# A change to a kernel

A Trainium2 kernel in raw Bass. Each change is traced through the code before it is run; then its result is given, and at the end why.

## The inputs

From the reference program:

~~~python
kernel_name = 'mk_prb_d2_jaxref_r8_184e05'
~~~

The reference program's inputs, by name, type and shape:

~~~text
L0_attn_h_t: float32 [8, 1024, 128]
L0_attn_W_DQ: float32 [128, 32]
L0_attn_b_DQ: float32 [32]
L0_attn_W_UQ: float32 [32, 1024]
L0_attn_b_UQ: float32 [1024]
L0_attn_W_DKV: float32 [128, 32]
L0_attn_b_DKV: float32 [32]
L0_attn_W_UK: float32 [32, 1024]
L0_attn_b_UK: float32 [1024]
L0_attn_W_UV: float32 [32, 1024]
L0_attn_b_UV: float32 [1024]
L0_attn_W_QR: float32 [32, 256]
L0_attn_b_QR: float32 [256]
L0_attn_W_KR: float32 [128, 32]
L0_attn_b_KR: float32 [32]
L0_attn_W_O: float32 [1024, 128]
L0_attn_b_O: float32 [128]
L0_ffn_router_w: float32 [8, 128]
L0_ffn_w_gate: float32 [8, 256, 128]
L0_ffn_w_up: float32 [8, 256, 128]
L0_ffn_w_down: float32 [8, 128, 256]
L1_attn_qkv_w: float32 [384, 128]
L1_attn_qkv_b: float32 [384]
L1_attn_proj_w: float32 [128, 128]
L1_attn_proj_b: float32 [128]
L1_ffn_router_weight: float32 [8, 128]
L1_ffn_router_bias: float32 [8]
L1_ffn_gate_up_proj: float32 [8, 512, 128]
L1_ffn_gate_up_proj_bias: float32 [8, 512]
L1_ffn_down_proj: float32 [8, 128, 256]
L1_ffn_down_proj_bias: float32 [8, 128]
~~~

## The kernel

This version passes the check below. Parts that the changes do not touch are left out, as marked.

~~~python
from contextlib import ExitStack
import numpy as np
import concourse.bass as bass
from concourse import mybir
F32 = mybir.dt.float32
F32R = mybir.dt.float32r
ALU = mybir.AluOpType
ACT = mybir.ActivationFunctionType
X = mybir.AxisListType.X
P = 128
BATCH = 8
SEQ = 1024
NT = SEQ // P
D = 128
BANK = 512
HALVES = SEQ // BANK
HQ = P // 2
STRIPS = slice(0, HQ), slice(HQ, P)
LN_EPS = 1e-5
H0, DK, DC, DR = 8, 128, 32, 32
KD = DC + DR
SCALE = 1.0 / float(np.sqrt(DK + DR))
QUAD = P // DC
QUADS = H0 // QUAD
GROUPS = QUADS * NT
TILES = GROUPS * QUAD
T_LAG = 2
QUERY_LEAD = 1
QUAD_STEPS = QUERY_LEAD + NT * QUAD
TAIL_STEPS = 8
PERIOD = QUAD_STEPS + TAIL_STEPS
INV_LAG = 1
VALUES_LAG = 3
SCALES_LAG = 6
SCALED_LAG = 7
OUTPUT_STEPS = (PERIOD + QUAD_STEPS + 1, PERIOD + QUAD_STEPS + 3, PERIOD + QUAD_STEPS + 7)
OUTPUT_TILES = (range(0, 4), range(4, NT - 1), range(NT - 1, NT))
EARLY_APPLY = range(0, 3)
LATE_APPLY = range(3, NT - 1)
PLACES_STEP = QUERY_LEAD + QUAD - 1 + SCALED_LAG
PLACES_STEPS = 8
ROUTER_EXP_STEPS = (6, 14)
COMBINE_STEP = PERIOD + 16
NORM_STATS = 8
NORM_VAR = 13
NORM_APPLY = 17
NEXT_STEP = PERIOD + QUAD_STEPS + 2
NEXT_TOKENS_STEP = PERIOD + QUAD_STEPS + 6
NEXT_KEYS = 29
H1, D1 = 16, 8
EPS1 = 1e-6
E, F = 8, 256
FH = F // P
UNITS = E * FH * HALVES
JITTER2 = 0.02
TOP_K = 4
ALPHA, LIMIT = 1.702, 7.0
MINUS_INF = -3.0e38
EARLY_UNITS = 4
FLOW_SIGMOID = 2
SIGMOID_UNIT = 3
FLOW_SUMS = 4
FLOW_WEIGHTS = (4, 5, 6, 7, 8, 9)
FLOW_BIAS = 22
FLOW_SUMS2 = 12
FLOW_CONSERVED = (11, 12, 13, 14)
FLOW_ALLOC = 15
FLOW_VALUES = 16
FLOW_KV = 20
FLOW_OUT = 22
FLOW_HEADS = 25
FLOW_PROJ = 28
DOWN_LAG = 4
DVE_STEPS = 61
DVE_STEPS_BEFORE = 2
GATE_SLOTS = 4
UNITS_EACH = FH * HALVES
CHUNKS = E * FH
CHUNK_SLOTS = 4
CHUNK = 2 * 2 * P
BLOCKS = (2 * SEQ + E * (P - 1)) // P
ROWS = BLOCKS * P
BLOCK_GROUPS = -(-BLOCKS // 4)
TRANSPOSE_LAG = 2
BLOCK_DOWN_LAG = 4
GATHERS = 4
LATE_BLOCK = 9
PREP_FIRST = 1 + NT + BLOCKS
def group_blocks(q):
    return range(4 * q, min(4 * q + 4, BLOCKS))
def tile_of(w):
    quad, s = divmod(w, PERIOD)
    if not 0 <= quad < QUADS or not QUERY_LEAD <= s < QUAD_STEPS:
        return None
    return quad * NT * QUAD + s - QUERY_LEAD
def heads_of(w):
    quad, s = divmod(w, PERIOD)
    if not 0 <= quad < QUADS or s > 2:
        return ()
    return [(quad * QUAD, quad * QUAD + 1), (quad * QUAD + 2,), (quad * QUAD + 3,)][s]
def group_at(w, lag):
    t = tile_of(w - lag)
    return t // QUAD if t is not None and t % QUAD == QUAD - 1 else None
class Signal:
    def __init__(self, sem, per, start):
        self.sem, self.per, self.start = sem, per, start
    def at(self, b, k):
        return k if b is None else b.times(self.per) + (self.start + k)
class Sequence:
    def __init__(self, index):
        self.index = index
    def times(self, n):
        return self.index * n
def two_layer_kernel(nc, ins, out):
    with ExitStack() as ctx:
        def sb(name, shape, dt=F32):
            return ctx.enter_context(nc.sbuf_tensor(name, shape, dt))
        def signal(name, per=0, start=0):
            return Signal(ctx.enter_context(nc.semaphore(name)), per, start)
        x_in = sb("x_in", [P, NT, D])
        x_mid = sb("x_mid", [P, NT, D])
        xT_first = sb("xT_first", [P, SEQ])
        stats = sb("stats", [P, NT, 6])
        mean_var = sb("mean_var", [P, NT, 2])
        var_eps = sb("var_eps", [P, NT])
        rstd = sb("rstd", [P, NT])
        spare = sb("spare", [P, 2])
        minus_half = sb("minus_half", [P, NT])
        keys = sb("keys", [P, 2, BANK], F32R)
        q_parts = sb("q_parts", [P, QUAD, 2, SEQ], F32R)
        probs = sb("probs", [P, 3, SEQ])
        probsT = sb("probsT", [P, 2 * QUAD, SEQ])
        latent = sb("latent", [P, NT, DC])
        neg_max = sb("neg_max", [P, 4])
        row_sum = sb("row_sum", [P, 2, QUAD])
        inv_sum = sb("inv_sum", [P, 2, QUAD])
        out_room = sb("out_room", [P, BANK])
        scale_sb = out_room[:, 0:2 * P].rearrange("p (a b) -> p a b", a=2)
        o_latent = sb("o_latent", [P, QUADS, NT, P])
        q_flat = q_parts[:, :, :, :].rearrange("p a b c -> p (a b c)")
        x_high, x_low = q_flat[:, 4 * SEQ:5 * SEQ], q_flat[:, 5 * SEQ:6 * SEQ]
        w_split = sb("w_split", [P, CHUNK_SLOTS, 2, 2 * P], F32R)
        w_parts = nc.dram_tensor("w_parts", (CHUNKS, P, CHUNK), F32, kind="Internal").ap()
# ... lines 144 to 153 left out
        def heads(x):
            return x.rearrange("p n (h d) -> p n h d", d=D1)
        def per_head(x):
            return x.rearrange("p (n h) -> p n h", n=NT).unsqueeze(3).to_broadcast([P, NT, H1, D1])
# ... lines 158 to 173 left out
        gate_rows = nc.dram_tensor("gate_rows", (E, SEQ), F32, kind="Internal").ap()
# ... lines 175 to 189 left out
        x_norm = [x_norm_first[:, :, :], probs[:, 2, :].rearrange("p (n d) -> p n d", d=D)]
# ... lines 191 to 199 left out
        before = sb("before", [P, P])
# ... lines 201 to 203 left out
        x_rows = nc.dram_tensor("x_rows", (ROWS, D), F32, kind="Internal").ap()
        y_rows = nc.dram_tensor("y_rows", (ROWS, D), F32, kind="Internal").ap()
# ... lines 206 to 211 left out
        earlier = sb("earlier", [P, E, E])
# ... lines 213 to 234 left out
        def prep(parts, *shape):
            n = int(np.prod(shape))
            v = room[0:parts, take[0]:take[0] + n]
            take[0] += n
            return v.rearrange("p (a b) -> p a b", a=shape[0]) if len(shape) > 1 else v
        uq_T = prep(P, H0, DC + 1)
        uk_T = prep(P, H0, DC)
        uv_T = prep(P, H0, DC)
        wo_heads = prep(P, H0, D)
        b_uv = prep(P, H0)
        dq_T = prep(DC, D)
        b_dq1 = prep(DC + 1, 1)
        q_rope = prep(DC + 1, H0, DR)
        absorbed = prep(DC + 1, H0, P)
        b_o_in = prep(P, D)
        ps = ctx.enter_context(nc.psum_tensor("ps", [P, 8, BANK], F32))
        def turn_bank(t, c):
            return 4 + (2 * t + c) % 3
        def half_turned(t, c):
            return ps[:, turn_bank(t, c), :].rearrange("p (k q) -> p k q", k=NT)
        def half_of(t, c):
            return probsT[:, t % (2 * QUAD), :].rearrange("p (k q) -> p k q", k=NT)[:, :, c * HQ:(c + 1) * HQ]
        def banks(a, n=2):
            return ps[:, a:a + n, :].rearrange("p a b -> p (a b)")
        early_in = signal("early_in")
        late_in = signal("late_in")
        pool_consts = signal("pool_consts")
        prep_mm = signal("prep_mm")
        prep_sb = signal("prep_sb")
        prep_act = signal("prep_act")
        x_loaded = signal("x_loaded", 16, start=16)
        x_taken = signal("x_taken", 1)
        y_stored = signal("y_stored", 16, start=1)
        dve_step = signal("dve_step", DVE_STEPS, start=DVE_STEPS_BEFORE)
        var_ready = signal("var_ready", 3, start=1)
        rstd_ready = signal("rstd_ready", 3, start=1)
        norm_ready = signal("norm_ready", 2 * NT, start=NT)
        normT_ready = signal("normT_ready", 4, start=2)
        xT_ready = signal("xT_ready", 4, start=2)
        k_proj = signal("k_proj", 1, start=1)
        keys_high = signal("keys_high", 2, start=2)
        keys_ready = signal("keys_ready", 2, start=2)
        latent_mm = signal("latent_mm", 1, start=1)
        latent_ready = signal("latent_ready", 1, start=1)
        logits_taken = signal("logits_taken", 1, start=1)
        q_proj = signal("q_proj", H0)
        q_high = signal("q_high", H0)
        q_ready = signal("q_ready", H0)
        scores_ready = signal("scores_ready", TILES)
        max_ready = signal("max_ready", TILES)
        exp_done = signal("exp_done", TILES)
        pT_low = signal("pT_low", TILES)
# ... lines 287 to 379 left out
        EARLY = 16 * (len(early) + len(early_rows))
        LATE = 16 * (len(late) + len(late_rows))
        block = ctx.enter_context(nc.Block())
        @block.sync
        def _(sp):
# ... lines 385 to 406 left out
            def load_chunk(f):
                f %= CHUNKS
                sp.dma_start(w_split[:, f % CHUNK_SLOTS, :, :].rearrange("p h c -> p (h c)").bitcast(F32), w_parts[f, :, :]
                             ).then_inc(w_loaded[f % CHUNK_SLOTS].sem, 16)
            for f in range(CHUNK_SLOTS):
                load_chunk(f)
            for index in range(BATCH):
                b = Sequence(index)
                sp.wait_ge(norm_ready.sem, norm_ready.at(b, 0))
                sp.wait_ge(x_taken.sem, x_taken.at(b, 1))
                sp.dma_start(x_in[:, :, :], ins["x"][bass.ds((index + 1) % BATCH, 1), :, :].rearrange("a (n p) d -> p (a n) d", p=P)
# ... lines 418 to 429 left out
                def load_row(e):
                    if e >= GATE_SLOTS:
                        sp.wait_ge(h_ready.sem, h_ready.at(b, (e - GATE_SLOTS + 1) * UNITS_EACH))
                    sp.dma_start(gate_bc[:, e % GATE_SLOTS, :], gate_rows[e, :].partition_broadcast(P)
                                 ).then_inc(rows_ready[e % GATE_SLOTS].sem, 16)
# ... lines 435 to 446 left out
        def _(pool):
# ... lines 448 to 451 left out
            nc.gpsimd.memset(earlier[:, :, :], 1.0).then_inc(pool_consts.sem, 1)
            pool.wait_ge(pool_consts.sem, 5)
            nc.gpsimd.affine_select(out=ident[:, :], in_=ident[:, :], compare_op=ALU.not_equal, fill=1.0, base=0,
                                    pattern=[[-1, P]], channel_multiplier=1).then_inc(pool_consts.sem, 1)
            nc.gpsimd.affine_select(out=same_head[:, :, :], in_=same_head[:, :, :], compare_op=ALU.is_ge, fill=0.0,
                                    base=0, pattern=[[-D1, H1], [0, D1]], channel_multiplier=1
                                    ).then_inc(pool_consts.sem, 1)
            pool.wait_ge(pool_consts.sem, 7)
            nc.gpsimd.affine_select(out=same_head[:, :, :], in_=same_head[:, :, :], compare_op=ALU.is_ge, fill=0.0,
                                    base=D1 - 1, pattern=[[D1, H1], [0, D1]], channel_multiplier=-1
# ... lines 462 to 465 left out
            nc.gpsimd.memset(before[:, :], 1.0).then_inc(pool_consts.sem, 1)
            pool.wait_ge(pool_consts.sem, 10)
            nc.gpsimd.affine_select(out=before[:, :], in_=before[:, :], compare_op=ALU.is_ge, fill=0.0, base=-1,
                                    pattern=[[1, P]], channel_multiplier=-1).then_inc(pool_consts.sem, 1)
            nc.gpsimd.memset(probs[:, :, :], 0.0).then_inc(rows_zeroed.sem, 1)
            def inverse_deviation(b, k, tiles=slice(0, NT)):
                pool.wait_ge(var_ready.sem, var_ready.at(b, k))
                nc.gpsimd.tensor_tensor(rstd[:, tiles], var_eps[:, tiles], minus_half[:, tiles], ALU.pow
                                        ).then_inc(rstd_ready.sem, 1)
            inverse_deviation(None, 1)
            pool.wait_ge(prep_sb.sem, PREP_FIRST + H0 + 4)
            for index in range(BATCH):
                b = Sequence(index)
                pool.wait_ge(y_stored.sem, y_stored.at(b, 0))
                pool.wait_ge(x_loaded.sem, x_loaded.at(b, 0))
                nc.gpsimd.tensor_tensor(x_mid[:, :, :], x_in[:, :, :],
                                        b_o[:, :].unsqueeze(1).to_broadcast([P, NT, D]), ALU.add
                                        ).then_inc(x_taken.sem, 1)
                pool.wait_ge(pos_ready.sem, pos_ready.at(b, 1))
                nc.gpsimd.tensor_tensor(pool_spare[:, 0:1], minus_half[:, 0:1], minus_half[:, 0:1], ALU.mult)
                for k in range(2):
                    for n in range(NT):
                        nc.gpsimd.indirect_dma_start(
                            out=x_rows[:, :], out_offset=bass.IndirectOffsetOnAxis(pos_i[:, k * NT + n:k * NT + n + 1], 0),
                            in_=x_norm[0][:, n, :], in_offset=None).then_inc(scattered.sem, 16)
                inverse_deviation(b, 1)
                pool.wait_ge(ys_stored.sem, ys_stored.at(b, 16 * BLOCK_GROUPS))
                nc.gpsimd.tensor_tensor(pool_spare[:, 1:2], minus_half[:, 0:1], minus_half[:, 0:1], ALU.mult)
                for n in range(NT):
# ... lines 495 to 501 left out
                for u in range(UNITS):
                    e, c = u // (FH * HALVES), u % HALVES
                    if u % UNITS_EACH == 0:
                        slot, use = e % GATE_SLOTS, e // GATE_SLOTS
                        pool.wait_ge(rows_ready[slot].sem, rows_ready[slot].at(b, 16 * (use + 1)))
                    pool.wait_ge(gu_done.sem, gu_done.at(b, u + 1))
                    if u >= 5:
                        pool.wait_ge(down_done.sem, down_done.at(b, u - 4))
                    nc.gpsimd.tensor_tensor(ffn_h[u % 5], ffn_gu[:, u % 3, :],
                                            gate_bc[:, e % GATE_SLOTS, c * BANK:(c + 1) * BANK], ALU.mult
                                            ).then_inc(h_ready.sem, 1)
                    if u == FLOW_WEIGHTS[4]:
                        pool.wait_ge(inv_flow_ready.sem, inv_flow_ready.at(b, 1))
                        nc.gpsimd.tensor_tensor(heads(weighted[:, :, D:2 * D]), heads(flow_k),
                                                per_head(inv_flow[:, 1, :]), ALU.mult).then_inc(weighted_k.sem, 1)
                    if u == FLOW_BIAS:
                        if index == 0:
                            pool.wait_ge(late_in.sem, LATE)
                        pool.wait_ge(norm_ready.sem, norm_ready.at(b, 2 * NT))
                        nc.gpsimd.tensor_tensor(x_mid[:, :, :], x_mid[:, :, :],
                                                b_proj[:, :].unsqueeze(1).to_broadcast([P, NT, D]), ALU.add
                                                ).then_inc(bias_added.sem, 1)
                    if u == FLOW_VALUES:
                        pool.wait_ge(flow_act.sem, flow_act.at(b, 2))
                        nc.gpsimd.tensor_tensor(heads(v_comp), heads(flow_v), per_head(source_exp), ALU.mult
                                                ).then_inc(v_ready.sem, 1)
        @block.scalar
        def _(act):
            def copy_xT(b, l, before, bank):
                for c in range(2):
                    act.wait_ge(normT_ready.sem, normT_ready.at(b, before + c + 1))
                    nc.scalar.copy(xT[l][:, c * BANK:(c + 1) * BANK], ps[:, bank + c, :]).then_inc(xT_ready.sem, 1)
            def router_exp(b, k):
                act.wait_ge(shift_ready.sem, shift_ready.at(b, k + 1))
                src = r_c if k == 1 else r_a
                nc.scalar.activation(r_exp[:, k % 2, :, :], src[:, :, :], ACT.Exp).then_inc(r_exp_done.sem, 1)
            def copy_gatesT(b):
                act.wait_ge(gateT_mm.sem, gateT_mm.at(b, 1))
                nc.scalar.copy(gate_wT, banks(4)[0:E, :]).then_inc(gateT_ready.sem, 1)
            def experts_out(b):
                for c in range(HALVES):
                    act.wait_ge(down_done.sem, down_done.at(b, UNITS))
                    nc.scalar.copy(y_T[:, c * BANK:(c + 1) * BANK], ps[:, 4 + c, :]).then_inc(yT_ready.sem, 1)
            def make_keys_high(b):
                act.wait_ge(k_proj.sem, k_proj.at(b, 1))
                for c, rows in enumerate(STRIPS):
                    nc.scalar.activation(keys[rows, 0, :], ps[rows, 6 + c, :], ACT.Identity, bias=b_k[rows, :]
                                         ).then_inc(keys_high.sem, 1)
            copy_xT(None, 0, 0, 6)
# ... lines 551 to 559 left out
            for index in range(BATCH):
                b = Sequence(index)
                def query_high(h):
                    act.wait_ge(q_proj.sem, q_proj.at(b, h + 1))
                    nc.scalar.activation(q_parts[:, h % QUAD, 0, :], banks(2 * (h % QUAD)), ACT.Identity,
                                         bias=b_q[:, h:h + 1]).then_inc(q_high.sem, 1)
                def split_high():
                    act.wait_ge(xT_ready.sem, xT_ready.at(b, 4))
                    nc.scalar.copy(x_high, xT[1]).then_inc(x_high_ready.sem, 1)
                def attention_step(w):
                    t = tile_of(w - T_LAG)
                    if t is not None:
                        if t >= 2 * QUAD:
                            act.wait_ge(u_ready.sem, u_ready.at(b, t // QUAD - 1))
                        if index == 0 and t == QUAD:
                            act.wait_ge(parts_stored[0].sem, 16)
                        act.wait_ge(pT_low.sem, pT_low.at(b, t + 1))
                        nc.scalar.copy(half_of(t, 0), half_turned(t, 0)).then_inc(low_copied.sem, 1)
                    g = group_at(w, SCALES_LAG)
                    if g is not None:
                        if g >= 2:
                            act.wait_ge(u_scaled.sem, u_scaled.at(b, g - 1))
                        act.wait_ge(u_ready.sem, u_ready.at(b, g + 1))
                        nc.scalar.copy(scale_sb[:, g % 2, :], ps[:, 7, P:2 * P]).then_inc(scale_ready.sem, 1)
                    for h in heads_of(w):
                        query_high(h)
                    t = tile_of(w)
                    if t is not None:
                        if t >= 3:
                            act.wait_ge(pT_high.sem, pT_high.at(b, t - 2))
                        g = t // QUAD
                        if g >= 2 and t % QUAD == 0:
                            act.wait_ge(inv_ready.sem, inv_ready.at(b, g - 1))
                        if index == 0 and t == 0:
                            act.wait_ge(rows_zeroed.sem, 17)
                        act.wait_ge(max_ready.sem, max_ready.at(b, t + 1))
                        nc.scalar.activation(probs[:, t % 3, :], banks(2 * (t % 2)), ACT.Exp,
                                             bias=neg_max[:, t % 4:t % 4 + 1],
                                             accum_out=row_sum[:, g % 2, t % QUAD:t % QUAD + 1]
                                             ).then_inc(exp_done.sem, 1)
                    if w in ROUTER_EXP_STEPS:
                        router_exp(b, ROUTER_EXP_STEPS.index(w))
                    if w == NEXT_STEP:
                        copy_xT(b, 0, 0, 2)
                for w in range(QUAD_STEPS + T_LAG):
                    attention_step(w)
                def tokens_high(q):
                    n = len(group_blocks(q)) * P
                    act.wait_ge(xsT_mm.sem, xsT_mm.at(b, q + 1))
                    nc.scalar.copy(xs_parts[0][:, 4 * P * q:4 * P * q + n], ps[:, 2, 0:n]).then_inc(xs_high_ready.sem, 1)
                tokens_high(0)
                for j in range(BLOCKS + BLOCK_DOWN_LAG):
                    if QUAD_STEPS + T_LAG + j < PERIOD:
                        attention_step(QUAD_STEPS + T_LAG + j)
                    if j < BLOCKS:
# ... lines 615 to 620 left out
                    i = j - TRANSPOSE_LAG
                    if 0 <= i < BLOCKS:
                        if i >= 4:
                            act.wait_ge(ys_mm.sem, ys_mm.at(b, i // 4))
                        act.wait_ge(hT_mm.sem, hT_mm.at(b, i + 1))
                        nc.scalar.copy(block_hT[i % 3], ps[:, 3 + i % 2, 0:F]).then_inc(hT_copied.sem, 1)
                    if j % 4 == 1 and j // 4 + 1 < BLOCK_GROUPS:
                        tokens_high(j // 4 + 1)
                    if index == 0 and j == LATE_BLOCK:
                        act.wait_ge(late_in.sem, LATE)
                        nc.scalar.mul(w_down[1][:, :, :], w_down[1][:, :, :], 1.0 / ALPHA).then_inc(prep_act.sem, 1)
                for w in range(PERIOD, 2 * PERIOD):
                    if w == PERIOD + QUERY_LEAD:
                        act.wait_ge(ys_stored.sem, ys_stored.at(b, 16 * BLOCK_GROUPS))
                    attention_step(w)
                copy_xT(b, 1, 2, 4)
                split_high()
                router_exp(b, 2)
                if index == 0:
                    act.wait_ge(limits_ready.sem, 3)
                for u in range(UNITS):
                    act.wait_ge(gu_ready.sem, gu_ready.at(b, u + 1))
                    nc.scalar.activation(ffn_g[:, u % 3, :], ps[:, u % 2, :], ACT.Relu, scale=-1.0,
                                         bias=room_of_gate[:, u // HALVES:u // HALVES + 1]).then_inc(gate_lim.sem, 1)
                    if u == 0:
                        copy_gatesT(b)
                    if u == SIGMOID_UNIT:
                        act.wait_ge(z_ready.sem, z_ready.at(b, NT))
                        nc.scalar.activation(qkv[:, :, 0:2 * D], qkv[:, :, 0:2 * D], ACT.Tanh, scale=0.5
                                             ).then_inc(sig_tanh.sem, 1)
                    act.wait_ge(gate_lim.sem, gate_lim.at(b, u + 1))
                    if u >= 3:
                        act.wait_ge(gu_done.sem, gu_done.at(b, u - 2))
                    nc.scalar.activation(ffn_s[:, u % 3, :], ffn_g[:, u % 3, :], ACT.Silu, scale=-ALPHA,
                                         bias=silu_bias[:, 0:1]
                                         ).then_inc(silu_done.sem, 1)
                    if u in (FLOW_SUMS2, FLOW_SUMS2 + 1):
# ... lines 658 to 660 left out
                    if u == FLOW_ALLOC:
                        act.wait_ge(conserved_ready.sem, conserved_ready.at(b, 1))
                        nc.scalar.activation(sink_alloc, conserved[:, 0, :], ACT.Tanh, scale=0.5
                                             ).then_inc(flow_act.sem, 1)
                        nc.scalar.activation(source_exp, conserved[:, 1, :], ACT.Exp).then_inc(flow_act.sem, 1)
# ... lines 666 to 674 left out
        def _(dve):
# ... lines 676 to 682 left out
            def link(ins, aggregates_next=False):
                count[0] += 1
                ins.then_inc(dve_step.sem, 1)
                dve.wait_ge(dve_step.sem, dve_step.at(b, count[0]))
                if aggregates_next:
                    nc.vector.memset(spare[:, 0:1], 0.0)
            def norm_stats(x, tiles):
                for n in tiles:
                    last = nc.vector.bn_stats(stats[:, n, :], x[:, n, :])
                return last
            def norm_variance(first=0, end=NT):
                for n in range(first, end):
                    last = nc.vector.bn_aggr(mean_var[:, n, :], stats[:, n, :])
                link(last)
                nc.vector.tensor_scalar(var_eps[:, first:end], mean_var[:, first:end, 1], LN_EPS, None, ALU.add
                                        ).then_inc(var_ready.sem, 1)
            def norm_apply(l, x, tiles):
                for n in tiles:
                    nc.vector.tensor_scalar(x_norm[l][:, n, :], x[:, n, :], mean_var[:, n, 0:1], rstd[:, n:n + 1],
                                            ALU.subtract, ALU.mult).then_inc(norm_ready.sem, 1)
            def make_keys():
                for c, rows in enumerate(STRIPS):
                    dve.wait_ge(keys_high.sem, keys_high.at(b, c + 1))
                    nc.vector.scalar_tensor_tensor(keys[rows, 1, :], ps[rows, 6 + c, :], b_k[rows, :],
                                                   keys[rows, 0, :].bitcast(F32), ALU.add, ALU.subtract
                                                   ).then_inc(keys_ready.sem, 1)
            def take_latents(b, bank):
                dve.wait_ge(latent_mm.sem, latent_mm.at(b, 1))
                both = ps[:, bank, 0:NT * (DC + E)].rearrange("p (n c) -> p n c", n=NT)
                nc.vector.tensor_copy(logits_first[:, :, :], both[:, :, DC:DC + E]).then_inc(logits_taken.sem, 1)
                nc.vector.tensor_tensor(latent[:, :, :], both[:, :, 0:DC],
                                        b_dkv[:, :].unsqueeze(1).to_broadcast([P, NT, DC]), ALU.add
                                        ).then_inc(latent_ready.sem, 1)
# ... lines 716 to 718 left out
            norm_variance()
            dve.wait_ge(rstd_ready.sem, 1)
            norm_apply(0, x_in, range(NT))
            assert count[0] == DVE_STEPS_BEFORE, count[0]
# ... lines 723 to 752 left out
            for index in range(BATCH):
                b, count[0] = Sequence(index), 0
                def wide(v):
                    return v.unsqueeze(2).to_broadcast([P, NT, E])
# ... lines 757 to 866 left out
                def experts_add(b):
                    for c in range(2):
                        dve.wait_ge(y_mm.sem, y_mm.at(b, c + 1))
                        nc.vector.tensor_tensor(
                            x_mid[:, 4 * c:4 * c + 4, :], x_mid[:, 4 * c:4 * c + 4, :],
                            ps[:, 6 + c, :].rearrange("p (n d) -> p n d", d=D), ALU.add).then_inc(y_added.sem, 1)
                route, place = route_two(), places()
                def split_low():
                    dve.wait_ge(x_high_ready.sem, x_high_ready.at(b, 1))
                    nc.vector.tensor_tensor(x_low, xT[1], x_high.bitcast(F32), ALU.subtract
                                            ).then_inc(x_low_ready.sem, 1)
                def attention_step(w):
# ... lines 879 to 892 left out
                    for h in heads_of(w):
                        dve.wait_ge(q_high.sem, q_high.at(b, h + 1))
                        nc.vector.scalar_tensor_tensor(
                            q_parts[:, h % QUAD, 1, :], banks(2 * (h % QUAD)), b_q[:, h:h + 1],
                            q_parts[:, h % QUAD, 0, :].bitcast(F32), ALU.add, ALU.subtract).then_inc(q_ready.sem, 1)
                        if h == 0 and index > 0:
                            experts_add(Sequence(index - 1))
# ... lines 900 to 914 left out
                    if COMBINE_STEP <= w < COMBINE_STEP + 2 * NT:
# ... lines 916 to 920 left out
                        else:
                            dve.wait_ge(combined.sem, combined.at(b, 2 * n + 1))
                        nc.vector.scalar_tensor_tensor(x_mid[:, n, :], y_pair[:, choice, n, :],
                                                       (r_s1, r_s2)[choice][:, n:n + 1], x_mid[:, n, :],
                                                       ALU.mult, ALU.add).then_inc(combined.sem, 1)
                    g = group_at(w, INV_LAG)
# ... lines 927 to 931 left out
                    if w - 1 in OUTPUT_STEPS:
                        c = OUTPUT_STEPS.index(w - 1)
                        if c == 0:
                            dve.wait_ge(combined.sem, combined.at(b, 2 * NT))
                        dve.wait_ge(o_ready.sem, o_ready.at(b, c + 1))
                        tiles = OUTPUT_TILES[c]
                        first, end = tiles[0], tiles[-1] + 1
                        nc.vector.tensor_tensor(x_mid[:, first:end, :], x_mid[:, first:end, :],
                                                banks(0)[:, first * P:end * P].rearrange("p (n d) -> p n d", d=D), ALU.add
                                                ).then_inc(o_added.sem, 1)
                        dve.wait_ge(o_added.sem, o_added.at(b, c + 1))
                        last = norm_stats(x_mid, tiles)
                        if c >= 1:
                            link(last, aggregates_next=True)
                        if c == 1:
                            norm_variance(0, NT - 1)
                        if c == 2:
                            norm_variance(NT - 1, NT)
                            norm_apply(1, x_mid, LATE_APPLY)
                    if w == 2 * PERIOD - 1:
                        dve.wait_ge(rstd_ready.sem, rstd_ready.at(b, 2))
                        norm_apply(1, x_mid, EARLY_APPLY)
                for w in range(QUAD_STEPS + T_LAG):
                    attention_step(w)
                def tokens_low(q):
                    n = len(group_blocks(q)) * P
                    dve.wait_ge(xs_high_ready.sem, xs_high_ready.at(b, q + 1))
                    nc.vector.tensor_tensor(xs_parts[1][:, 4 * P * q:4 * P * q + n], ps[:, 2, 0:n],
                                            xs_parts[0][:, 4 * P * q:4 * P * q + n].bitcast(F32), ALU.subtract
                                            ).then_inc(xs_low_ready.sem, 1)
                def outputs(q):
                    part = group_blocks(q)
                    dve.wait_ge(ys_mm.sem, ys_mm.at(b, q + 1))
                    nc.vector.tensor_copy(ys[:, part[0]:part[-1] + 1, :].rearrange("p j d -> p (j d)"),
                                          ps[:, 5 + q % 2, 0:len(part) * D]).then_inc(ys_ready.sem, 1)
                assert next(route, "end") == "end" and next(place, "end") == "end"
                for j in range(BLOCKS + BLOCK_DOWN_LAG + 1):
                    if QUAD_STEPS + T_LAG + j < PERIOD:
                        attention_step(QUAD_STEPS + T_LAG + j)
                    if j == 0:
# ... lines 972 to 1000 left out
                    if NORM_APPLY <= j < NORM_APPLY + NT // 2:
                        k = j - NORM_APPLY
                        if k == 0:
                            dve.wait_ge(scattered.sem, scattered.at(b, 16 * 2 * NT))
                            dve.wait_ge(rstd_ready.sem, rstd_ready.at(b, 1))
                        norm_apply(0, x_in, (2 * k, 2 * k + 1))
                for w in range(PERIOD, 2 * PERIOD + 1):
                    attention_step(w)
                dve.wait_ge(rstd_ready.sem, rstd_ready.at(b, 3))
                norm_apply(1, x_mid, range(NT - 1, NT))
                def limits(u):
                    f = u // HALVES
                    dve.wait_ge(gu_ready.sem, gu_ready.at(b, u + 1))
                    if u >= 3:
                        dve.wait_ge(gu_done.sem, gu_done.at(b, u - 2))
                    nc.vector.tensor_scalar(ffn_u[u % 3], ps[:, 2 + u % 2, :], b_up[:, f:f + 1], 1.0 + LIMIT,
                                            ALU.add, ALU.min).then_inc(up_lim.sem, 1)
                def biased(n):
                    dve.wait_ge(qkv_mm.sem, qkv_mm.at(b, n + 1))
                    nc.vector.tensor_tensor(qkv[:, n, :], ps[:, 6 + n % 2, 0:3 * D], b_qkv[:, :], ALU.add
                                            ).then_inc(z_ready.sem, 1)
                def product(u):
                    dve.wait_ge(up_lim.sem, up_lim.at(b, u + 1))
                    dve.wait_ge(silu_done.sem, silu_done.at(b, u + 1))
                    if u >= 3:
                        dve.wait_ge(h_ready.sem, h_ready.at(b, u - 2))
                    nc.vector.scalar_tensor_tensor(ffn_gu[:, u % 3, :], ffn_u[u % 3], 1.0 - LIMIT,
                                                   ffn_s[:, u % 3, :], ALU.max, ALU.mult).then_inc(gu_done.sem, 1)
# ... lines 1029 to 1042 left out
                def flow_products(x, total):
                    link(nc.vector.scalar_tensor_tensor(tmp, x, EPS1, total.unsqueeze(1).to_broadcast([P, NT, D]),
                                                        ALU.add, ALU.mult))
                def flow_sums(dst):
                    link(nc.vector.tensor_reduce(dst, tmp.rearrange("p n (h d) -> p (n h) d", d=D1), X, ALU.add))
                def flow_step(u):
# ... lines 1049 to 1106 left out
                    if u == FLOW_PROJ - 1:
                        dve.wait_ge(bias_added.sem, bias_added.at(b, 1))
                        for c in range(2):
                            dve.wait_ge(proj_mm.sem, proj_mm.at(b, c + 1))
                            nc.vector.tensor_tensor(
                                x_mid[:, 4 * c:4 * c + 4, :], x_mid[:, 4 * c:4 * c + 4, :],
                                ps[:, 6 + c, :].rearrange("p (n d) -> p n d", d=D), ALU.add
                            ).then_inc(proj_added.sem, 1)
                for u in range(UNITS):
                    if u >= 2 and u + 1 < UNITS:
                        limits(u + 1)
                    if u >= 1:
                        product(u)
                    flow_step(u)
                    if u == NEXT_KEYS:
                        make_keys()
                dve.wait_ge(proj_added.sem, proj_added.at(b, 2))
                if index == BATCH - 1:
                    experts_add(b)
                assert count[0] == DVE_STEPS, count[0]
        @block.tensor
        def _(pe):
            def transpose_norm(b, l, bank):
                for n in range(NT):
                    pe.wait_ge(norm_ready.sem, norm_ready.at(b, l * NT + n + 1))
                    mm = nc.tensor.transpose(ps[:, bank + n // 4, (n % 4) * P:(n % 4 + 1) * P], x_norm[l][:, n, :],
                                             ident[:, :])
                    if n % 4 == 3:
                        mm.then_inc(normT_ready.sem, 1)
            def key_projection(b):
                pe.wait_ge(xT_ready.sem, xT_ready.at(b, 2))
                for c in range(HALVES):
                    mm = nc.tensor.matmul(ps[:, 6 + c, :], w_k[:, :], xT[0][:, c * BANK:(c + 1) * BANK],
                                          start=True, stop=True)
                mm.then_inc(k_proj.sem, 1)
            def latents(b, bank, tiles):
                pe.wait_ge(xT_ready.sem, xT_ready.at(b, 2))
                for n in tiles:
                    mm = nc.tensor.matmul(ps[:, bank, n * (DC + E):(n + 1) * (DC + E)], xT[0][:, n * P:(n + 1) * P],
                                          w_tokens[:, :], start=True, stop=True)
                if tiles[-1] == NT - 1:
                    mm.then_inc(latent_mm.sem, 1)
            def router(b, bank):
                for n in range(NT):
                    if n % 4 == 0:
                        pe.wait_ge(xT_ready.sem, xT_ready.at(b, 2 + n // 4 + 1))
                    mm = nc.tensor.matmul(ps[:, bank, n * E:(n + 1) * E], xT[1][:, n * P:(n + 1) * P], w_router1[:, :],
                                          start=True, stop=True)
                mm.then_inc(logits_mm.sem, 1)
            def gates_transpose(b):
                pe.wait_ge(gate_ready.sem, gate_ready.at(b, 1))
                for n in range(NT):
                    mm = nc.tensor.transpose(ps[0:E, 4 + n // 4, (n % 4) * P:(n % 4 + 1) * P], gate_w[:, n, :],
                                             ident[:, :])
                mm.then_inc(gateT_mm.sem, 1)
# ... lines 1162 to 1180 left out
                def down(u):
                    f, c = u // HALVES, u % HALVES
                    pe.wait_ge(h_ready.sem, h_ready.at(b, u + 1))
                    nc.tensor.matmul(ps[:, 4 + c, :], w_down[1][:, f, :], ffn_h[u % 5], start=False,
                                     stop=(f == E * FH - 1)).then_inc(down_done.sem, 1)
                def down_biases():
                    pe.wait_ge(gateT_ready.sem, gateT_ready.at(b, 1))
                    for c in range(HALVES):
                        nc.tensor.matmul(ps[:, 4 + c, :], b_down[:, :], gate_wT[:, c * BANK:(c + 1) * BANK],
                                         start=True, stop=False)
                def qkv_tile(n):
                    if n >= 2:
                        pe.wait_ge(z_ready.sem, z_ready.at(b, n - 1))
                    nc.tensor.matmul(ps[:, 6 + n % 2, 0:3 * D], xT[1][:, n * P:(n + 1) * P], w_qkv[:, :],
                                     start=True, stop=True).then_inc(qkv_mm.sem, 1)
# ... lines 1196 to 1227 left out
                def tokens(q):
                    if q == 0:
                        pe.wait_ge(xs_loaded.sem, xs_loaded.at(b, 16))
                    else:
                        pe.wait_ge(xs_low_ready.sem, xs_low_ready.at(b, q))
                    for i, j in enumerate(group_blocks(q)):
                        mm = nc.tensor.transpose(ps[:, 2, i * P:(i + 1) * P], xs[:, j, :], ident[:, :])
                    mm.then_inc(xsT_mm.sem, 1)
                def gate_up(j):
                    if j % 4 == 0:
                        pe.wait_ge(xs_low_ready.sem, xs_low_ready.at(b, j // 4 + 1))
                    if j >= 2:
                        pe.wait_ge(block_done.sem, block_done.at(b, j - 1))
                    at = slice(j * P, (j + 1) * P)
                    for part, (h, x) in enumerate(((0, 0), (0, 1), (1, 0))):
                        mm = nc.tensor.matmul(ps[:, j % 2, :], xs_parts[x][:, at],
                                              w_res_flat[:, bass.ds(first[j] * 4 + h * 2 * F, 2 * F)],
                                              start=(part == 0), stop=(part == 2))
                    mm.then_inc(block_mm.sem, 1)
                def turn(j):
                    pe.wait_ge(block_done.sem, block_done.at(b, j + 1))
                    if j >= 2:
                        pe.wait_ge(hT_copied.sem, hT_copied.at(b, j - 1))
                    for i in range(FH):
                        mm = nc.tensor.transpose(ps[:, 3 + j % 2, i * P:(i + 1) * P], block_h[j % 3][:, i * P:(i + 1) * P],
                                                 ident[:, :])
                    mm.then_inc(hT_mm.sem, 1)
                def down(j):
                    q = j // 4
                    pe.wait_ge(hT_copied.sem, hT_copied.at(b, j + 1))
                    if j % 4 == 0 and q >= 2:
                        pe.wait_ge(ys_ready.sem, ys_ready.at(b, q - 1))
                    for i in range(FH):
                        mm = nc.tensor.matmul(ps[:, 5 + q % 2, (j % 4) * D:(j % 4 + 1) * D],
                                              block_hT[j % 3][:, i * P:(i + 1) * P],
                                              w_down_flat[:, bass.ds(first[j] + i * D, D)],
                                              start=(i == 0), stop=(i == FH - 1))
                    if j % 4 == 3 or j == BLOCKS - 1:
                        mm.then_inc(ys_mm.sem, 1)
# ... lines 1267 to 1308 left out
            for index in range(BATCH):
                b = Sequence(index)
                def scores(t):
                    j, n = t % QUAD, (t // QUAD) % NT
                    if t == 0:
                        pe.wait_ge(keys_ready.sem, keys_ready.at(b, 0))
                    if n == 0:
                        pe.wait_ge(q_ready.sem, q_ready.at(b, (t // (NT * QUAD)) * QUAD + j + 1))
                    for part, (q, k) in enumerate(((0, 0), (0, 1), (1, 0))):
                        for c, rows in enumerate(STRIPS):
                            mm = nc.tensor.matmul(ps[:, 2 * (t % 2) + c, :], q_parts[rows, j, q, n * P:(n + 1) * P],
                                                  keys[rows, k, :], start=(part == 0), stop=(part == 2))
                    mm.then_inc(scores_ready.sem, 1)
                def transpose_probs(t):
                    pe.wait_ge(exp_done.sem, exp_done.at(b, t + 1))
                    if t == 0:
                        pe.wait_ge(latent_ready.sem, latent_ready.at(b, 0))
                        pe.wait_ge(y_added.sem, y_added.at(b, 0))
                    if t % (NT * QUAD) == 0:
                        pe.wait_ge(q_ready.sem, q_ready.at(b, (t // (NT * QUAD) + 1) * QUAD))
                    if t == NT * QUAD:
                        pe.wait_ge(ys_ready.sem, ys_ready.at(b, BLOCK_GROUPS))
                    if t >= 1:
                        pe.wait_ge(low_copied.sem, low_copied.at(b, t))
                    if t >= 2:
                        pe.wait_ge(high_copied.sem, high_copied.at(b, t - 1))
                    for k in range(NT):
                        for c, done in enumerate((pT_low, pT_high)):
                            rows = STRIPS[c]
                            mm = nc.tensor.transpose(ps[:, turn_bank(t, c), k * HQ:(k + 1) * HQ],
                                                     probs[rows, t % 3, k * P:(k + 1) * P], ident[rows, rows])
                            if k == NT - 1:
                                mm.then_inc(done.sem, 1)
                def values(g, i):
                    if i == 0:
# ... lines 1344 to 1347 left out
                    for k in range(2 * i, 2 * i + 2):
                        for j in range(QUAD):
                            nc.tensor.matmul(ps[DC * j:DC * (j + 1), 7, 0:P], latent[:, k, :],
                                             probsT[:, (g % 2) * QUAD + j, k * P:(k + 1) * P],
                                             start=(k == 0), stop=(k == NT - 1))
                    if g == 0 and i == NT // 2 - 1:
                        pe.wait_ge(chosen_ready.sem, chosen_ready.at(b, 1))
                        counts = 2 * P + (NT + 1) * E
# ... lines 1356 to 1369 left out
                def output(c):
                    tiles = OUTPUT_TILES[c]
                    pe.wait_ge(u_scaled.sem, u_scaled.at(b, GROUPS - NT + tiles[-1] + 1))
                    if c == 0:
                        pe.wait_ge(exp_done.sem, exp_done.at(b, TILES - 1))
                    for n in tiles:
                        for quad in range(QUADS):
                            mm = nc.tensor.matmul(ps[:, n // 4, (n % 4) * P:(n % 4 + 1) * P], o_latent[:, quad, n, :],
                                                  w_o[:, quad, :], start=(quad == 0), stop=(quad == QUADS - 1))
                    mm.then_inc(o_ready.sem, 1)
# ... lines 1380 to 1394 left out
                def attention_step(w):
                    for h in heads_of(w):
                        if h == QUAD or h == 0 and index > 0:
                            continue
                        queries(h)
                    if w == NEXT_STEP:
                        transpose_norm(b, 0, 2)
                    if w == NEXT_TOKENS_STEP:
                        latents(b, 6, range(0, 3))
                    t = tile_of(w)
                    if t is not None:
                        if t % (NT * QUAD) >= 2:
                            pe.wait_ge(exp_done.sem, exp_done.at(b, t - 1))
                        scores(t)
                    t = tile_of(w - T_LAG)
                    if t is not None:
                        transpose_probs(t)
                    if w in OUTPUT_STEPS:
                        output(OUTPUT_STEPS.index(w))
                    for i in range(NT // 2):
                        g = group_at(w, VALUES_LAG + i)
                        if g is not None:
                            values(g, i)
                def attention_tail(j):
                    if j == BLOCKS + 2:
                        queries(QUAD)
                    if QUAD_STEPS + T_LAG + j < PERIOD:
                        attention_step(QUAD_STEPS + T_LAG + j)
# ... lines 1423 to 1491 left out
                def next_queries():
                    if index + 1 < BATCH:
                        pe.wait_ge(gate_lim.sem, gate_lim.at(b, UNITS))
                        pe.wait_ge(up_lim.sem, up_lim.at(b, UNITS))
                        queries(0)
                experts(b, flow_step, next_queries)
def kernel(**inputs):
    import concourse.bacc as _bacc
    from concourse.bass_utils import run_bass_kernel_spmd as _run
    def get(name):
        return np.asarray(inputs[name])
    def head_T(w, heads):
        return w.reshape(w.shape[0], heads, -1).transpose(2, 1, 0)
    def stack(w, bias):
        return np.concatenate([w, bias[None, :]], axis=0)
    a0, a1, f0, f1 = "L0_attn_", "L1_attn_", "L0_ffn_", "L1_ffn_"
# ... lines 1508 to 1511 left out
    def gate_up(gate, up):
        return np.stack([w.transpose(2, 0, 1).reshape(D, E * FH, P) for w in (gate, up)], axis=2)
    def down(w):
        return w.transpose(2, 0, 1).reshape(FH, P, E, D).transpose(1, 2, 0, 3).reshape(P, E * FH, D)
    def column(bias):
        return bias.reshape(E * FH, P).T
    arrays = {
# ... lines 1519 to 1549 left out
    ins = {k[3:]: nc.dram_tensor(k, v.shape, mybir.dt.from_np(v.dtype), kind="ExternalInput").ap()
           for k, v in arrays.items()}
    out = nc.dram_tensor("out", (BATCH, SEQ, D), F32, kind="ExternalOutput").ap()
# ... lines 1553 to 1557 left out
~~~

## The check

Each version is built for the chip and then run in the instruction-level simulator with its race detector on. The run must end, and the outputs must be finite and agree with the reference within bounds. A version can fail by a data race, a semaphore race, a deadlock, NaN or inf, wrong values, a read of memory that it has not written, or a refusal by the build. The simulator fills memory that was never written with NaN and refuses most reads of bytes that still belong to an earlier tile.

## Change 1, to the kernel above

~~~diff
--- before.py
+++ after.py
@@ -124,6 +124,7 @@
         mean_var = sb("mean_var", [P, NT, 2])
         var_eps = sb("var_eps", [P, NT])
         rstd = sb("rstd", [P, NT])
+        minus_mean = sb("minus_mean", [P, len(EARLY_APPLY)])
         spare = sb("spare", [P, 2])
         minus_half = sb("minus_half", [P, NT])
         keys = sb("keys", [P, 2, BANK], F32R)
@@ -268,7 +269,9 @@
         dve_step = signal("dve_step", DVE_STEPS, start=DVE_STEPS_BEFORE)
         var_ready = signal("var_ready", 3, start=1)
         rstd_ready = signal("rstd_ready", 3, start=1)
-        norm_ready = signal("norm_ready", 2 * NT, start=NT)
+        norm_ready = signal("norm_ready", 2 * NT - len(EARLY_APPLY), start=NT)
+        mean_scaled = signal("mean_scaled", 1)
+        norm_act = signal("norm_act", len(EARLY_APPLY))
         normT_ready = signal("normT_ready", 4, start=2)
         xT_ready = signal("xT_ready", 4, start=2)
         k_proj = signal("k_proj", 1, start=1)
@@ -517,7 +520,8 @@
                     if u == FLOW_BIAS:
                         if index == 0:
                             pool.wait_ge(late_in.sem, LATE)
-                        pool.wait_ge(norm_ready.sem, norm_ready.at(b, 2 * NT))
+                        pool.wait_ge(norm_ready.sem, norm_ready.at(b, 2 * NT - len(EARLY_APPLY)))
+                        pool.wait_ge(norm_act.sem, norm_act.at(b, len(EARLY_APPLY)))
                         nc.gpsimd.tensor_tensor(x_mid[:, :, :], x_mid[:, :, :],
                                                 b_proj[:, :].unsqueeze(1).to_broadcast([P, NT, D]), ALU.add
                                                 ).then_inc(bias_added.sem, 1)
@@ -633,6 +637,10 @@
                     if w == PERIOD + QUERY_LEAD:
                         act.wait_ge(ys_stored.sem, ys_stored.at(b, 16 * BLOCK_GROUPS))
                     attention_step(w)
+                act.wait_ge(mean_scaled.sem, mean_scaled.at(b, 1))
+                for n in EARLY_APPLY:
+                    nc.scalar.activation(x_norm[1][:, n, :], x_mid[:, n, :], ACT.Identity, scale=rstd[:, n:n + 1],
+                                         bias=minus_mean[:, n:n + 1]).then_inc(norm_act.sem, 1)
                 copy_xT(b, 1, 2, 4)
                 split_high()
                 router_exp(b, 2)
@@ -947,10 +955,11 @@
                             norm_variance(0, NT - 1)
                         if c == 2:
                             norm_variance(NT - 1, NT)
+                            dve.wait_ge(rstd_ready.sem, rstd_ready.at(b, 2))
+                            nc.vector.scalar_tensor_tensor(minus_mean[:, :], mean_var[:, EARLY_APPLY[0]:EARLY_APPLY[-1] + 1, 0],
+                                                           -1.0, rstd[:, EARLY_APPLY[0]:EARLY_APPLY[-1] + 1],
+                                                           ALU.mult, ALU.mult).then_inc(mean_scaled.sem, 1)
                             norm_apply(1, x_mid, LATE_APPLY)
-                    if w == 2 * PERIOD - 1:
-                        dve.wait_ge(rstd_ready.sem, rstd_ready.at(b, 2))
-                        norm_apply(1, x_mid, EARLY_APPLY)
                 for w in range(QUAD_STEPS + T_LAG):
                     attention_step(w)
                 def tokens_low(q):
@@ -1128,7 +1137,10 @@
         def _(pe):
             def transpose_norm(b, l, bank):
                 for n in range(NT):
-                    pe.wait_ge(norm_ready.sem, norm_ready.at(b, l * NT + n + 1))
+                    if l == 1 and n in EARLY_APPLY:
+                        pe.wait_ge(norm_act.sem, norm_act.at(b, n + 1))
+                    else:
+                        pe.wait_ge(norm_ready.sem, norm_ready.at(b, l * (NT - len(EARLY_APPLY)) + n + 1))
                     mm = nc.tensor.transpose(ps[:, bank + n // 4, (n % 4) * P:(n % 4 + 1) * P], x_norm[l][:, n, :],
                                              ident[:, :])
                     if n % 4 == 3:
@@ -1324,8 +1336,8 @@
                     if t == 0:
                         pe.wait_ge(latent_ready.sem, latent_ready.at(b, 0))
                         pe.wait_ge(y_added.sem, y_added.at(b, 0))
-                    if t % (NT * QUAD) == 0:
-                        pe.wait_ge(q_ready.sem, q_ready.at(b, (t // (NT * QUAD) + 1) * QUAD))
+                    if t % (NT * QUAD) < 2:
+                        pe.wait_ge(q_ready.sem, q_ready.at(b, t // (NT * QUAD) * QUAD + 3 + t % (NT * QUAD)))
                     if t == NT * QUAD:
                         pe.wait_ge(ys_ready.sem, ys_ready.at(b, BLOCK_GROUPS))
                     if t >= 1:
~~~

### Trace

1. Hunks in order.
 - `minus_mean`, [P, 3] fp32, is a new SBUF buffer (12 bytes per partition).
 - `norm_ready` goes from 16 to 13 counts per trip, start 8. `mean_scaled` (1 per trip) and `norm_act` (3 per trip) are new.
 - Pool at `FLOW_BIAS` waits for `norm_ready` +13 and `norm_act` +3 before it writes `x_mid`.
 - ACT writes tiles 0..2 of `x_norm[1]`, which is `probs[:, 2, :]`, from `x_mid`, `rstd` and `minus_mean`.
 - DVE computes `minus_mean` at w = 82. The block at w = 81 goes.
 - PE `transpose_norm` takes per-tile waits from two semaphores.
 - PE `transpose_probs` waits on `q_ready` at the first two tiles of a quad, with counts quad*4+3 and quad*4+4.

2. Space and semaphores. The 12 bytes are small and the total cannot be formed, because allocations are left out. Two semaphores join a list that is partly left out, and the Trainium skill's page on the architecture gives 256 per core. Nothing printed indicates exhaustion.

3. Does `norm_ready` still add up? The prologue gives 8. In trip b, `norm_apply(0, x_in, (2k, 2k+1))` for k = 0..3 gives 8, then `LATE_APPLY` = 3..6 gives 4, and tile 7 gives 1. The total is 13. Trip 0 runs 8 to 21, trip 3 starts at 47, and trip 7 runs 99 to 112. Layer 0 waits `at(b, n+1)`, in trip 0 9..16. Layer 1 waits `at(b, 5+n+1)` for n = 3..7: 9..13 past the base, where tile 3 is the ninth increment and tile 7 the thirteenth. With `b` None and l = 0 the wait is n+1, as needed. SP's `at(b, 0)` is 8+13b, the end of the preceding trip. Printed uses agree.

4. Do the new semaphores match? `norm_act.at(b, n+1)` is 3b+n+1, and ACT increments three times in tile order: 1, 2, 3, then 4, 5, 6, and 22..24 in trip 7. `mean_scaled.at(b, 1)` is b+1 against one increment per trip. Each has one incrementing engine in a fixed order, so no other increment can meet a wait.

5. The removed block carried the `rstd_ready` wait for both early and late tiles. PERIOD = 41, so it ran at w = 81, and the c = 2 block runs at w = 82, since OUTPUT_STEPS[2] = 81. Is late `rstd` now unguarded? No: `dve.wait_ge(rstd_ready.sem, rstd_ready.at(b, 2))` now stands before `norm_apply(1, x_mid, LATE_APPLY)`. Tile 7 keeps its wait for 3.

6. Is each operand of the new DVE op written? `mean_var[:, 0:3, 0]` comes from `norm_variance(0, NT - 1)` at c = 1, whose `link(last)` waits for bn_aggr to complete. The Trainium skill's VectorE page warns that DRAIN does not protect same-engine reads after writes; the `dve_step` wait does. `rstd[:, 0:3]` comes from Pool's second inverse, and its call is left out, but the removed block read the same three columns behind the same count. Shapes are [P, 3] throughout, all SBUF fp32, starting at partition 0. The immediate form computes (mean * -1) * rstd. No `link` is added, so `DVE_STEPS` remains 61.

7. Does ACT see complete data? DVE waits `o_added` for each c before its statistics, so the `x_mid` additions for tiles 0..2 are complete before `mean_scaled` rises. Pool's `rstd` write reaches ACT through DVE's wait and `mean_scaled`. ACT computes rstd*x - mean*rstd, which is the same normalization in fp32. Scale and bias as per-partition pointers are what the ScalarE page describes.

8. Is `probs[:, 2, :]` free when ACT overwrites it? The last tile with t % 3 = 2 is t = 62. PE transposes it at w = 41 + 31 + 2 = 74 (local tile 30, local step 31, plus lag 2), and `output(2)` is issued at 81. The page on TensorE states that matmuls complete in program order. DVE waits `o_ready.at(b, 3)`, then signals `mean_scaled`, so ACT is behind the read. DVE writes tiles 3..7 of the same buffer, disjoint columns. The next ACT overwrite is t = 2 of trip b+1, far after `copy_xT(b, 1, 2, 4)` waited for the transposes that read it.

9. Later overwrites of ACT's inputs. `x_mid`: Pool's bias addition waits `norm_act` +3, and DVE's projection addition waits `bias_added`. `rstd`: Pool's next write follows its own `norm_act` wait. `minus_mean`: DVE's next write in trip b+1 follows the `bias_added` wait, which is behind `norm_act`. All three close.

10. Can ACT stall the loop? ACT waits for `mean_scaled` after w = 81. DVE reaches it through `o_ready` 3 (PE, w = 81), `var_ready` 2 and Pool. PE's step 81 needs `u_scaled`, whose ACT feed is the scale copy: the last group ends at t = 63, local step 32, plus 6 is w = 79, already issued by ACT. Next-layer `copy_xT(b, 0, 0, 2)` is at w = 76, also earlier. The printed chain has no cycle. Where PE calls `transpose_norm(b, 1, ...)` is left out; its needs come from ACT and DVE work that no longer waits on PE at that point.

11. The weaker `q_ready` wait. `turn_bank` gives t = 0: banks 4, 5; t = 1: banks 6, 4; t = 2: banks 5, 6. For t = 32: (64) % 3 = 1, so banks 5 and 6, not 4 and 5.

12. Does t = 32 therefore write bank 6 while head 7 is still being read? Head 7 occupies `banks(2 * (7 % 4))` = banks 6 and 7, and its DVE read ends with `q_ready` count 8. At t = 32 the new wait is 1*4+3+0 = 7, where the old one was 8. PE issues `queries(7)` at w = 43 and `transpose_probs(32)` at w = 44. Between them stands only `scores(34)`: j = 2, n = 0, waiting for `q_ready` 4+2+1 = 7. `scores(35)`, which waits for 8, is issued at w = 45, too late.

13. Could another wait at t = 32 supply it? `exp_done` 33 is ACT's exp of t = 32 at w = 42, which precedes `query_high(7)` at w = 43. `ys_ready` concerns the block outputs. `low_copied` 32 and `high_copied` 31 concern tiles 31 and 30: ACT's low copy of t = 31 falls at w = 34, before head 7. `scores(34)` waits `exp_done` 33 as well. None covers head 7's reads by ACT (`query_high`) or DVE (`scalar_tensor_tensor` on banks 6 and 7).

14. Consequence: the c = 1 transposes of t = 32 write bank 6, columns 0..511, while ACT or DVE may be reading the head 7 projection there. The PSUM page makes such an overlap a collision in the same bank and quadrant; nothing stalls it. In quad 0 the mapping fits (banks 4, 5 need head 2; t = 1 needs head 3), so t = 0 closes. For t = 33, (66) % 3 = 0, banks 4 and 5, with wait 8: safe, but after the damage.

15. Forecast: the normalization hand-over is sound. The first fault is expected at t = 32 of trip 0, where the bank rotation is one off from quad 0 and PE overwrites bank 6 unordered with the reads of head 7. Wrong values could follow if the timing truly loses the data, but the race detector should object first. The left-out part of `queries` cannot order reads that come after its own matmuls.

Verdict before the run: it fails with a data race (chance of passing: 5 in 100).

### Result

The version failed with a data race.

~~~text
PsumBankConflict: PSUM bank conflict (core 0): PE WRITE(ps) and the earlier Activation READ(ps) both use PSUM bank 6, partitions 0-31, and nothing orders them: the earlier instruction is Activation instruction #144 and engine PE is only synchronized with Activation instructions through #143.
Prior Instruction I-2768 : ACT Activation wait:S[q_proj]>=8 out=[dt.float32r@q_parts_set+6144:[[8192, 128], [1, 1024]]] in=[dt.float32@ps_set+3072:[[4096, 128], [1, 1024]], dt.float32@b_q_set+7:[[8, 128], [1, 1]], 1, 0] func=ActivationFunctionType.Identity  update:S[q_high]++1
Current Instruction I-19866 :  PE Matmult out=[dt.float32@ps_set+3072:[[4096, 128], [1, 64]]] in=[dt.float32@ident_set+8256:[[128, 64], [1, 64]], dt.float32@probs_set+198656:[[3072, 64], [1, 128]]] start_tensor_calc=True stop_tensor_calc=True is_transpose=True tile_size=(64, 128) tile_position=(64, 0) 
~~~

## Trying a fix

Step 12 found this fault: I-2768 waits `q_proj` >= 8, so it is head 7's ACT read (#144); I-19866, tile position (64, 0), is the c = 1 transpose of t = 32. Both use bank 6. The wait must reach 8 whenever `turn_bank` names bank 6.

~~~diff
--- before.py
+++ after.py
@@ -1338,5 +1338,6 @@
                         pe.wait_ge(y_added.sem, y_added.at(b, 0))
                     if t % (NT * QUAD) < 2:
-                        pe.wait_ge(q_ready.sem, q_ready.at(b, t // (NT * QUAD) * QUAD + 3 + t % (NT * QUAD)))
+                        pe.wait_ge(q_ready.sem, q_ready.at(b, t // (NT * QUAD) * QUAD + 3
+                                                           + (6 in (turn_bank(t, 0), turn_bank(t, 1)))))
                     if t == NT * QUAD:
                         pe.wait_ge(ys_ready.sem, ys_ready.at(b, BLOCK_GROUPS))
~~~

The counts become 3, 4, 8 and 7 for t = 0, 1, 32 and 33, matching banks 4 and 5; 6 and 4; 5 and 6; 4 and 5. `queries(7)` is issued at w = 43, before the t = 32 wait at w = 44, so the old count 8 returns without a new cycle. The early wait for head 2 stays. The remaining risk is a hidden fault in the normalization hand-over or a left-out user of `norm_ready`; its printed counts and orders close. Chance of passing: 86 in 100.

The patched version passed the check.

The run confirms the wait in the simulator; the patched version was not run on a chip. It cures the fault and gives up the early start at t = 32, whose bank 5 half needs only head 6; the 7 at t = 33 adds nothing after 8. "The wait must reach 8 whenever `turn_bank` names bank 6" holds only for quad 1: t = 1 needs 4.

## Why change 1 failed

A transpose may enter a bank only after both readers of the head projected there have finished. `q_ready` stands for both, because DVE's subtraction waits for `q_high` and increments `q_ready` afterwards. Before the change, one wait per quad covered all four heads, so the starting bank did not matter. The smaller counts match quad 0 only: 32 is no multiple of 3.

On a chip, not run, the transpose could overwrite the projection before ACT or DVE reads it.

The trace in hindsight. The forecast was right, and steps 11 to 13 decided it. Step 12 makes a false statement: it says that only `scores(34)` stands between `queries(7)` and `transpose_probs(32)`, but `scores(33)` is issued at w = 43 after `queries(7)`. It waits only for `q_ready` 4+1+1 = 6, so the conclusion stands. Step 10 rests partly on left-out lines ("its needs come from ACT and DVE work"), and step 6 on Pool's unprinted second inverse. Step 10 also calls `copy_xT(b, 0, 0, 2)` next-layer; it copies layer 0 of the next trip. Step 9 is too wide where it says that Pool's next write of `rstd` follows its `norm_act` wait: the third inverse comes before that wait, since `norm_ready` +13 includes tile 7, which waits for `rstd_ready` 3. That write is clear of ACT's three columns only if its unprinted call leaves them out. The patched version keeps the normalization hand-over of steps 3 to 10 and passes, which settles it for the simulator only.

To carry over. When one wait is split into smaller counts matched to rotating PSUM banks, recompute for every round which bank each tile enters before the full count has been waited for, because a rotation whose length does not divide the round does not restart at the same bank: here 3 banks, and two halves for each of 32 tiles.
